# A change to a kernel

A Trainium2 kernel in Tile for eight cores. Each change is traced through the code before it is run; then its result is given, and at the end why.

## The inputs

From the reference program:

~~~python
kernel_name = 'mk_perceiver_d1_seqx_r4_dbbf55'
~~~

The reference program's inputs, by name, type and shape, before any split over the cores:

~~~text
x: bfloat16 [32, 64, 256]
ctx_1024: bfloat16 [32, 1601, 256]
L0_xattn_Wq: bfloat16 [256, 256]
L0_xattn_bq: bfloat16 [256]
L0_xattn_Wk: bfloat16 [256, 256]
L0_xattn_bk: bfloat16 [256]
L0_xattn_Wv: bfloat16 [256, 256]
L0_xattn_bv: bfloat16 [256]
L0_xattn_gamma: bfloat16 [256]
L0_xattn_beta: bfloat16 [256]
L0_attn_w_kv: bfloat16 [256, 512]
L0_attn_w_q: bfloat16 [128, 256]
L0_attn_b_q: bfloat16 [128]
L0_attn_w_out: bfloat16 [256, 256]
L0_attn_b_out: bfloat16 [256]
L0_ffn_router_w: bfloat16 [16, 256]
L0_ffn_router_bias: bfloat16 [16]
L0_ffn_up_proj: bfloat16 [16, 256, 128]
L0_ffn_gate_proj: bfloat16 [16, 256, 128]
L0_ffn_down_proj: bfloat16 [16, 128, 256]
L0_ffn_sh_gate: bfloat16 [256, 256]
L0_ffn_sh_up: bfloat16 [256, 256]
L0_ffn_sh_down: bfloat16 [256, 256]
~~~

## The kernel

This version passes the check below. Parts that the changes do not touch are left out, as marked.

~~~python
from concourse import mybir
F32 = mybir.dt.float32
BF = mybir.dt.bfloat16
HF = mybir.dt.float16
AF = mybir.ActivationFunctionType
ALU = mybir.AluOpType
AX = mybir.AxisListType
EPS = 1e-5
NK = 1601
# ... lines 10 to 15 stand in the diff
    return {"x": (every, None, None), "ctx_1024": (every, None, None)}
def kernel(tc, ins, outs):
    nc = tc.nc
    out = outs[0]
    groups = [list(range(8))]
    with (
        tc.sbuf_pool(name="const", bufs=1) as cp,
        tc.sbuf_pool(name="work", bufs=2) as wp,
    ):
        x1r = [cp.tile([128, 256], F32, name=f"x1r{t}") for t in range(2)]
        evt = cp.tile([32, 8, 8, 256], BF, name="evt")
        ev = [evt[t * 16:t * 16 + 16] for t in range(2)]
        with tc.collective(
            replica_groups=groups,
            shared_outs=[x1r[0][:], x1r[1][:], evt[:]],
            sems=5,
        ) as cc:
            with tc.manual_schedule(engines=MANUAL):
                body(tc, nc, ins, out, cp, wp, x1r, ev, cc)
def body(tc, nc, ins, out, cp, wp, x1r, ev, cc):
    x, ctx = ins["x"], ins["ctx_1024"]
    def rows2(ap):
        return ap.rearrange("(h p) f -> p h f", p=128)
    def load(name, shape, view, eng=None):
        t = cp.tile(shape, BF, name="w_" + name)
        (eng or nc.sync).dma_start(out=t[:], in_=view)
# ... lines 42 to 51 stand in the diff
    bq = load("bq", [128, 2], ins["L0_xattn_bq"].rearrange("(h p) -> p h", p=128), nc.scalar)
    nc.scalar.preload_act_table_set("natural_log_exp_and_others")
    C = {}
    CT = cp.tile([TAIL, 4, 256], BF, name="CT")
    def load_ctx(b, k):
        C[b, k] = cp.tile([128, 4, 256], BF, name=f"C{b}_{k}")
        v = ctx[b, 0:1536, :].rearrange("(p t) d -> p t d", t=12)
        nc.sync.dma_start(out=C[b, k][:], in_=v[:, k * 4:k * 4 + 4, :])
    def key_tile(b, i):
        return C[b, i // 4][:, i % 4] if i < 12 else CT[:, b]
    for k in range(3):
        load_ctx(0, k)
        load_ctx(2, k)
    nc.sync.dma_start(out=CT[:], in_=ctx[:, 1536:NK, :].rearrange("b k d -> k b d"))
    for k in range(3):
        load_ctx(1, k)
        load_ctx(3, k)
    wv = load("v", [128, 2, 256], rows2(ins["L0_xattn_Wv"]))
    bv = bcast("v", ins["L0_xattn_bv"], 256)
    gam = bcast("gam", ins["L0_xattn_gamma"], 256)
# ... lines 72 to 78 stand in the diff
    rw = load("rw", [16, 256], ins["L0_ffn_router_w"][:, :])
    rb = bcast("rb", ins["L0_ffn_router_bias"], 16)
    shg = load("shg", [128, 2, 256], rows2(ins["L0_ffn_sh_gate"]))
    shu = load("shu", [128, 2, 256], rows2(ins["L0_ffn_sh_up"]))
    shd = load("shd", [128, 2, 256], rows2(ins["L0_ffn_sh_down"]))
    gate, up, down = [], [], []
    gv = ins["L0_ffn_gate_proj"].rearrange("k (p i) e -> p k i e", i=2)
    uv = ins["L0_ffn_up_proj"].rearrange("k (p i) e -> p k i e", i=2)
    dv_ = ins["L0_ffn_down_proj"].rearrange("k e d -> e k d")
    for q in range(2):
        s = slice(q * 8, q * 8 + 8)
        gate.append(load(f"gate{q}", [128, 8, 2, 128], gv[:, s]))
        up.append(load(f"up{q}", [128, 8, 2, 128], uv[:, s]))
        down.append(load(f"down{q}", [128, 8, 256], dv_[:, s]))
    eps = cp.tile([128, 1], F32, name="eps")
    nc.vector.memset(eps[:], EPS)
    mhalf = cp.tile([128, 1], F32, name="mhalf")
    nc.vector.memset(mhalf[:], -0.5)
    zz = cp.tile([128, 512], BF, name="zz")
    nc.vector.memset(zz[:], 0.0)
    idf = cp.tile([128, 128], F32, name="idf")
    idb = cp.tile([128, 128], BF, name="idb")
    nc.gpsimd.memset(idf[:], 1.0)
    nc.gpsimd.affine_select(
        out=idf[:], in_=idf[:], compare_op=ALU.is_equal, fill=0.0, base=0,
        pattern=[[-1, 128]], channel_multiplier=1,
    )
    nc.vector.tensor_copy(idb[:], idf[:])
    idh = cp.tile([128, 128], HF, name="idh")
    nc.vector.tensor_copy(idh[:], idf[:])
# ... lines 109 to 124 left out
    sel = cp.tile([128, 16, 128], BF, name="sel")
    cbT = cp.tile([128, 128], BF, name="cbT")
    cbT1 = cp.tile([16, 128], BF, name="cbT1")
    cB = cp.tile([128, 16, 128], BF, name="cB")
    cB_dram = tc.dram_tile([16, 128], BF, name="cB_dram")
    at = [cp.tile([128, 16, 32], HF, name=f"at{a}") for a in range(2)]
    Vm = cp.tile([128, 8, 4, 4, 16], HF, name="Vm")
    Wr = [cp.tile([128, 8, 32], BF, name=f"wr{t}") for t in range(2)]
# ... lines 133 to 139 left out
    def flat(ap):
        return ap.rearrange("p a b -> p (a b)")
    class Norm:
        def __init__(self, src, pool_pow=False):
            self.st = wp.tile([128, 6], F32, name="st")
            self.mv = wp.tile([128, 2], F32, name="mv")
            self.rs = wp.tile([128, 1], F32, name="rs", bufs=4)
            self.src, self.pool_pow = src, pool_pow
        def stats(self):
            self.moments()
            self.rstd()
        def moments(self):
            nc.vector.bn_stats(out=self.st[:], in_=self.src)
            nc.vector.bn_aggr(out=self.mv[:], in_=self.st[:])
        def rstd(self):
            if self.pool_pow:
                nc.vector.tensor_scalar(
                    out=self.rs[:], in0=self.mv[:, 1:2], scalar1=EPS, scalar2=None, op0=ALU.add
                )
                nc.gpsimd.tensor_tensor(out=self.rs[:], in0=self.rs[:], in1=mhalf[:], op=ALU.pow)
            else:
                nc.scalar.activation(self.rs[:], self.mv[:, 1:2], AF.Ln, bias=eps[:])
                nc.scalar.activation(self.rs[:], self.rs[:], AF.Exp, scale=-0.5)
        def high(self, hi, eng=None):
            (eng or nc.vector).tensor_scalar(
                out=hi, in0=self.src, scalar1=self.mv[:, 0:1], scalar2=self.rs[:],
                op0=ALU.subtract, op1=ALU.mult,
            )
    with (
# ... lines 169 to 175 stand in the diff
        def ftile():
            return pm.tile([128, 512], F32, name="mm")
        def warm(n, p):
            for _ in range(n):
                nc.tensor.matmul(p[:], lhsT=zz[:, 0:128], rhs=zz[:], start=True, stop=True)
        def copy(eng, dst, src):
# ... lines 182 to 386 stand in the diff
            out=mask4[:].unsqueeze(2), in0=m16v[:, :, 0:1], in1=m16v[:, :, 1:2], op=ALU.add
        )
        woP = cp.tile([128, 2, 256], BF, name="woP")
        for o in range(2):
            nc.gpsimd.tensor_copy(
                woP[:, o, :].rearrange("p (h v) -> p h v", h=16),
# ... lines 393 to 399 stand in the diff
        )
        wx = cp.tile([P17, 2, 8, 16], BF, name="wx")
        for t in range(2):
            nc.gpsimd.tensor_copy(wx[:, t], wkv[:, t:32:2].unsqueeze(1).to_broadcast([P17, 8, 16]))
        wqT = cp.tile([128, 2, 128], BF, name="wqT")
        wqTp = cp.tile([128, 2, 128], BF, name="wqTp")
        rT = cp.tile([128, 2, 16], BF, name="rT")
        def prep_q():
            p = btile()
            for h in range(2):
                nc.tensor.transpose(p[:, h * 128:h * 128 + 128], w_q[:, h * 128:h * 128 + 128], idb[:])
                nc.tensor.transpose(
                    p[:, 256 + h * 16:256 + h * 16 + 16], rw[:, h:256:2], idb[0:16, 0:16]
                )
            nc.scalar.copy(flat(wqT[:]), p[:, 0:256])
            nc.scalar.copy(flat(rT[:]), p[:, 256:288])
            nc.gpsimd.tensor_copy(
                wqTp[:].rearrange("p h (a e) -> p h a e", a=16),
# ... lines 418 to 423 stand in the diff
                nc.tensor.matmul(
# ... lines 425 to 436 stand in the diff
            for c in range(2):
                for r_ in range(2):
                    o = c * 256 + r_ * 128
                    cols = src[:, r_, c:256:2] if interleaved else src[:, r_, c * 128:c * 128 + 128]
# ... lines 441 to 482 stand in the diff
        x1h = [cp.tile([128, 256], BF, name=f"x1h{t}") for t in range(2)]
        x1l = [cp.tile([128, 256], BF, name=f"x1l{t}") for t in range(2)]
        qs = [cp.tile([128, 8, 2, 16], F32, name="qs")]
        def X_T(t, eng):
            p = htile()
            for h in range(2):
                nc.tensor.transpose(p[:, h * 128:h * 128 + 128], Xh[t][:, h * 128:h * 128 + 128], idh[:])
            copy(eng, flat(XT[t][:]), p[:, 0:256])
        def q_proj(t):
            for h in range(2):
                nc.tensor.matmul(
                    (pq, pq1)[t][:, 0:128], lhsT=wqT[:, h, :], rhs=XT[t][:, h, :],
                    start=(h == 0), stop=(h == 1),
                )
        def q_out(t):
            nc.scalar.activation(
                qs[0][:, :, t, :], (pq, pq1)[t][:, 0:128].rearrange("p (j m) -> p j m", j=8),
                AF.Identity, bias=bq4[:], scale=0.25,
            )
        def u_proj(t):
            for h in range(2):
                nc.tensor.matmul(
# ... lines 505 to 528 stand in the diff
        pu = ps2.tile([128, 2, 256], F32, name="pu")
        pq = ps2.tile([128, 512], F32, name="pq")
# ... lines 531 to 547 stand in the diff
        u_proj(0)
        n2[1].moments()
        n2[1].rstd()
        for t in range(2):
            nc.tensor.matmul(pk[:, 0:136], lhsT=bqp[:], rhs=flat(Wb[t][:]), start=(t == 0), stop=False)
        X_T(0, "A")
        n2[1].high(Xh[1][:])
        for t in range(2):
            nc.gpsimd.tensor_tensor(out=x1b[t][:], in0=x1r[t][:], in1=bout[:], op=ALU.add)
            nc.gpsimd.tensor_copy(x1h[t][:], x1b[t][:])
            nc.gpsimd.tensor_tensor(out=x1l[t][:], in0=x1b[t][:], in1=x1h[t][:], op=ALU.subtract)
        u_proj(1)
        U = cp.tile([128, 2, 136], HF, name="U")
        nc.vector.tensor_copy(U[:], pu[:, :, 0:136])
        X_T(1, "A")
        q_proj(0)
        q_out(0)
        for h in range(2):
            nc.tensor.matmul(pk[:, 0:136], lhsT=wqTp[:, h, :], rhs=U[:, h, :], start=False, stop=(h == 1))
        q_proj(1)
        pv = ftile()
        for b in range(8):
            for t in range(2):
                for j in range(4):
                    nc.tensor.matmul(
# ... lines 573 to 576 left out
        Km = [cp.tile([128, 4, 4, P17], F32, name=f"Km{a}") for a in range(2)]
        pkv = pk[:, 0:136].rearrange("p (b k) -> p b k", b=8)
        q_out(1)
        for a in range(2):
            nc.vector.tensor_tensor(
                out=Km[a][:], in0=pkv[:, a * 4:a * 4 + 4].unsqueeze(2).to_broadcast([128, 4, 4, P17]),
                in1=mask4[:].unsqueeze(1).unsqueeze(3).to_broadcast([128, 4, 4, P17]), op=ALU.mult,
            )
        def v_out(j):
            copy(
                "A", Vm[j * 32:j * 32 + 32, :, :, j, :],
# ... lines 588 to 592 left out
        ps3_cm = tc.psum_pool(name="ps3", bufs=1)
# ... lines 594 to 596 left out
        for b in range(8):
            for g in range(4):
                r0 = 32 * (b % 4)
                c0 = g * 512 + (b // 4) * 68
                nc.tensor.matmul(
                    s4[r0:r0 + 32, c0:c0 + 68],
# ... lines 603 to 606 left out
        pw_ = ftile()
        warm(9, pw_)
        e = [wp.tile([128, 16, P17], F32, name="e") for a in range(2)]
        for a in range(2):
            sv = s4v[:, :, a * 68:a * 68 + 68].rearrange("p g (h k) -> p g h k", k=P17)
            mx = wp.tile([128, 16], F32, name="mx")
            nc.vector.tensor_reduce(
                out=mx[:].rearrange("p (g h) -> p g h", g=4), in_=sv, axis=AX.X, op=ALU.max
            )
            nc.vector.tensor_tensor(
                out=e[a][:].rearrange("p (g h) k -> p g h k", g=4), in0=sv,
                in1=mx[:].rearrange("p (g h) -> p g h", g=4).unsqueeze(3).to_broadcast([128, 4, 4, P17]),
                op=ALU.subtract,
            )
            nc.scalar.activation(e[a][:], e[a][:], AF.Exp)
# ... lines 622 to 624 left out
        aT = [cp.tile([128, 4, 128], HF, name=f"aT{a}") for a in range(2)]
        with (
            tc.psum_pool(name="psg", bufs=3) as pg_,
            tc.psum_pool(name="pso", bufs=1) as po_,
        ):
            oT = [cp.tile([128, 2, 8, 16], HF, name=f"oT{h}") for h in range(2)]
            po = [pg_.tile([128, 512], F32, name="gu") for h in range(2)]
            def probs(a):
                sm = wp.tile([128, 16], F32, name="sm")
                nc.vector.tensor_reduce(out=sm[:], in_=e[a][:], axis=AX.X, op=ALU.add)
                nc.vector.reciprocal(sm[:], sm[:])
                nc.vector.tensor_tensor(
                    out=at[a][:, :, 0:P17], in0=e[a][:],
                    in1=sm[:].unsqueeze(2).to_broadcast([128, 16, P17]), op=ALU.mult,
                )
                p = htile()
                for g in range(4):
                    nc.tensor.transpose(
                        p[:, g * 128:g * 128 + 128], flat(at[a][:, g * 4:g * 4 + 4, :]), idh[:]
                    )
                return p
            def heads(a, p, eng):
                copy(eng, flat(aT[a][:]), p[:, 0:512])
                for b in range(4):
                    for g in range(4):
                        r0 = 64 * (g % 2)
                        nc.tensor.matmul(
                            po[g // 2][r0:r0 + 64, a * 128 + b * 32:a * 128 + b * 32 + 32],
                            lhsT=flat(Vm[:, a * 4 + b, g]),
# ... lines 654 to 656 left out
            X3 = [cp.tile([128, 2, 128], HF, name=f"X3{t}") for t in range(2)]
            X3T = [cp.tile([128, 2, 128], HF, name=f"X3T{t}") for t in range(2)]
            cb = [cp.tile([128, 16], BF, name=f"cb{t}") for t in range(2)]
            py, n3, pt3, rt = [None] * 2, [None] * 2, [None] * 2, [dict() for _ in range(2)]
            def residual_in(t):
                py[t] = ftile()
                for n, src in enumerate((x1h, x1l)):
                    nc.tensor.matmul(
                        py[t][:, 0:256], lhsT=idb[:], rhs=src[t][:], start=(n == 0), stop=False
# ... lines 666 to 675 left out
            heads(0, pa0, "A")
            residual_in(1)
            heads(1, pa1, "D")
            for h in range(2):
                copy(
                    "DA"[h], oT[h][:], po[h][:, 0:256].rearrange("p (j t m) -> p t j m", j=8, t=2),
                )
            def norm3a(t):
                n3[t] = Norm(py[t][:, 0:256], pool_pow=True)
                n3[t].stats()
            def norm3b(t):
                nc.vector.tensor_scalar(
                    out=X3[t][:].rearrange("p i d -> p d i"),
                    in0=py[t][:, 0:256].rearrange("p (d i) -> p d i", i=2),
                    scalar1=n3[t].mv[:, 0:1], scalar2=n3[t].rs[:], op0=ALU.subtract, op1=ALU.mult,
                )
            def X3_T(t):
                pt3[t] = htile()
                for i in range(2):
                    nc.tensor.transpose(pt3[t][:, i * 128:i * 128 + 128], X3[t][:, i, :], idh[:])
            def X3_hi(t):
                nc.scalar.copy(flat(X3T[t][:]), pt3[t][:, 0:256])
            def route_mm(t):
                rt[t]["pl"] = pl = btile()[:].bitcast(F32)
                nc.tensor.matmul(pl[:, 0:16], lhsT=sel[:, 0, :], rhs=rb[:], start=True, stop=False)
# ... lines 701 to 704 left out
            def route_a(t):
                lg = rt[t]["pl"][:, 0:16]
                rt[t]["m8"] = m8 = wp.tile([128, 8], F32, name="m8")
                rt[t]["nb"] = nb = wp.tile([128, 1], F32, name="nb")
                nc.vector.max(m8[:], lg)
                nc.vector.tensor_scalar(
                    out=nb[:], in0=m8[:, 0:1], scalar1=m8[:, 1:2], scalar2=-0.5,
                    op0=ALU.add, op1=ALU.mult,
                )
            def route_b(t):
                lg = rt[t]["pl"][:, 0:16]
                rt[t]["th"] = th = wp.tile([128, 16], F32, name="thr")
                nc.scalar.activation(th[:], lg, AF.Tanh, bias=rt[t]["nb"][:])
            def route_c(t):
                lg = rt[t]["pl"][:, 0:16]
                top = wp.tile([128, 16], F32, name="top")
                nc.vector.tensor_scalar(
                    out=top[:], in0=lg, scalar1=rt[t]["m8"][:, 1:2], scalar2=0.5,
                    op0=ALU.is_ge, op1=ALU.mult,
                )
                nc.vector.scalar_tensor_tensor(
                    out=cb[t][:], in0=rt[t]["th"][:], scalar=1.0, in1=top[:], op0=ALU.add, op1=ALU.mult
                )
            def comb_T(t):
                pb = btile()
                nc.tensor.transpose(pb[0:16, 0:128], cb[t][:], idb[:])
                if t == 0:
                    nc.vector.tensor_copy(cbT[0:16, :], pb[0:16, 0:128])
                else:
                    nc.vector.tensor_copy(cbT1[:], pb[0:16, 0:128])
                    nc.sync.dma_start(out=cB_dram[:], in_=cbT1[:])
                    nc.sync.dma_start(
                        out=flat(cB[:]), in_=cB_dram[:].flatten().partition_broadcast(128)
                    )
            dst = out.rearrange("(m t) (s j) d -> t m s j d", t=2, j=8)
            accs = [po_.tile([128, 512], F32, name="acc"), None]
# ... lines 741 to 743 left out
            def gate_up(i):
# ... lines 745 to 747 left out
                for u in range(2):
                    k = kp * 2 + u
                    e_ = k - 2
                    for w in range(2):
                        for c in range(2):
                            if kp == 0:
                                lhs = (shgT, shuT)[w][:, c, k * 128:k * 128 + 128]
# ... lines 755 to 761 left out
            def silu(i):
                ths[i] = th = wp.tile([128, 256], BF, name="th", bufs=3)
                nc.scalar.activation(th[:], pgs[i][:, 0:256], AF.Silu)
            def gated(i):
                hus[i] = hu = wp.tile([128, 256], BF, name="hu", bufs=6)
                nc.vector.tensor_tensor(out=hu[:], in0=ths[i][:], in1=pgs[i][:, 256:512], op=ALU.mult)
# ... lines 768 to 771 left out
            def weigh(i):
# ... lines 773 to 776 left out
                hcs[i] = hc = wp.tile([128, 256], BF, name="hc", bufs=4)
                if t == 1:
                    nc.vector.tensor_tensor(
                        out=hc[:], in0=hus[i][:], in1=flat(cB[:, kp * 2 - 2:kp * 2, :]), op=ALU.mult
                    )
                    return
                pc = ftile()
                for u in range(2):
                    nc.tensor.matmul(
                        pc[:, u * 128:u * 128 + 128], lhsT=sel[:, kp * 2 + u - 2, :],
                        rhs=cbT[:], start=True, stop=True,
                    )
                nc.vector.tensor_tensor(out=hc[:], in0=hus[i][:], in1=pc[:, 0:256], op=ALU.mult)
            def down_proj(i):
                t, kp = step(i)
                first, last = i % 9 == 0, i % 9 == 8
                if first and t == 1:
                    accs[1] = ftile()
                for u in range(2):
                    k = kp * 2 + u
                    rhs = shdT[:, k, :] if kp == 0 else down[(k - 2) // 8][:, (k - 2) % 8, :]
                    nc.tensor.matmul(
                        accs[t][:, 0:256], lhsT=hcs[i][:, u * 128:u * 128 + 128], rhs=rhs,
                        start=(first and u == 0), stop=(last and u == 1),
                    )
                if not last:
                    return
                for p0, n, sem in ((0, 128, 2),) if t == 0 else ((0, 64, 3), (64, 64, 4)):
                    rows, js = slice(p0, p0 + n), slice(p0 // 16, (p0 + n) // 16)
                    y = wp.tile([128, 256], BF, name=f"y{p0}")
                    nc.vector.tensor_tensor(
                        out=y[rows], in0=accs[t][rows, 0:256], in1=x2[t][rows], op=ALU.add
                    )
                    land = ev[t][:, :, js, :]
                    inc = cc.remote_dma_broadcast_einops(
                        land, y[rows], remote_sem=cc.sems[sem], repeat="R (j m) d -> S m R j d",
                        sizes={"m": 16},
                    )
                    cc.wait_inc(cc.sems[sem], inc, acquire=[land])
                    (nc.scalar if p0 else nc.sync).dma_start(out=dst[t][:, :, js, :], in_=land)
# ... lines 817 to 819 left out
            warm(4, accs[0])
# ... lines 821 to 829 left out
            nc.scalar.copy(x2[0][:], py[0][:, 0:256])
# ... lines 831 to 875 left out
~~~

## The check

Each version is built for the chip and then run in the instruction-level simulator with its race detector on. The run must end, and the outputs must be finite and agree with the reference within bounds. A version can fail by a data race, a semaphore race, a deadlock, NaN or inf, wrong values, a read of memory that it has not written, or a refusal by the build. The simulator fills memory that was never written with NaN and refuses most reads of bytes that still belong to an earlier tile. Tile gives a tile its slot at its first write; tiles of one tag take their slots in the order in which the code first writes them, while other ready work may be reordered; a deadlock over slots is found when the kernel is built.

## Change 1, to the kernel above

~~~diff
--- before.py
+++ after.py
@@ -10,6 +10,16 @@
 NT = 13
 TAIL = NK - 12 * 128
 P17 = 17
+STAGE1 = """
+wkT:P T00:P xh0:D xh1:D wkTe:A xT0:P E00:D T20:P xe0:A E20:D xT1:P T01:P xe1:A T21:P
+E01:D q0:P E21:D q1:P qe0:A T02:P qe1:D T22:P E02:D p0:P p1:P pe0:A T03:P T10:P pe1:A
+E03:D E22:A S01:P E10:D S00:P M01:D S02:P M00:D T30:P M02:D S03:P T31:P E30:A M03:D
+T11:P N0:D E31:D X01:A T32:P E11:D X00:A T12:P E32:D S11:P X02:A E12:D S10:P X03:A S12:P
+M10:D T13:P PT00:P E13:D PT02:P M12:D PE00:A S13:P PT01:P M11:D C00:P X12:A M13:D N1:D
+PE01:D X10:A PT12:P PE02:D C01:P PE12:D X11:A C02:P sm0:D d1:D X13:A PT10:P ch0:A PT11:P
+al:A pr0:P PE10:A sm1:D C12:P PE11:A ra0:D C10:P chB:A C11:P rc0:D rs0:A prB:P chA:A
+rb0:D prA:P rA1:D ra1:D rc1:D rs1:A rb1:D
+"""
 MANUAL = {mybir.EngineType.PE, mybir.EngineType.Activation, mybir.EngineType.DVE}
 def input_shard_spec():
     every = ("core_a", "core_b", "hbm")
@@ -42,10 +52,10 @@
         return t
     def bcast(name, ap, n):
         return load("b" + name, [128, n], ap[:].partition_broadcast(128))
-    xt = cp.tile([128, 2, 256], BF, name="xt")
-    for l in range(2):
+    xt = [cp.tile([128, 256], BF, name=f"xt{t}") for t in range(2)]
+    for t in range(2):
         nc.sync.dma_start(
-            out=xt[l * 64:l * 64 + 64, :, :], in_=x[2 * l:2 * l + 2].rearrange("t q d -> q t d")
+            out=xt[t][:], in_=x.rearrange("(l t) q d -> t l q d", t=2)[t]
         )
     wk = load("k", [128, 2, 256], rows2(ins["L0_xattn_Wk"]), nc.scalar)
     wq = load("q", [128, 2, 256], rows2(ins["L0_xattn_Wq"]), nc.scalar)
@@ -72,7 +82,6 @@
     bet = bcast("bet", ins["L0_xattn_beta"], 256)
     w_q = load("wq2", [128, 256], ins["L0_attn_w_q"][:, :])
     wkv = load("wkv", [P17, 32], ins["L0_attn_w_kv"][0:P17, 0:32])
-    bq2 = load("bq2", [128, 1], ins["L0_attn_b_q"].rearrange("(p o) -> p o", o=1))
     bq2b = bcast("q2", ins["L0_attn_b_q"], 128)
     w_out = load("wout", [128, 2, 256], rows2(ins["L0_attn_w_out"]))
     bout = bcast("out", ins["L0_attn_b_out"], 256)
@@ -169,7 +178,11 @@
         tc.psum_pool(name="pstr", bufs=2) as ptr,
         tc.psum_pool(name="psm", bufs=2) as pm,
     ):
+        turn = [0]
         def btile():
+            turn[0] += 1
+            if turn[0] % 3 == 0 and turn[0] < 1000:
+                return ps1.tile([128, 1024], BF, name="x")
             return ptr.tile([128, 1024], BF, name="tr")
         def htile():
             return btile()[:].bitcast(HF)
@@ -182,205 +195,250 @@
             (nc.vector.tensor_copy if eng == "D" else nc.scalar.copy)(dst, src)
         ps1_cm = tc.psum_pool(name="ps1", bufs=1)
         ps1 = ps1_cm.__enter__()
-        SP4 = [(0, 512), (512, 1024), (1024, 1536), (1536, NK)]
-        cTk = {}
-        def stile(c):
-            return ps1.tile([128, 512], F32, name=f"s{c}")[:].bitcast(BF)
-        def ctx_T(b, k, eng, p=None):
-            p = btile() if p is None else p
-            for i in range(4):
-                n = k * 4 + i
-                for h in range(2):
-                    o = (h * 4 + i) * 128
-                    src = key_tile(b, n)
-                    nc.tensor.transpose(p[:, o:o + 128], src[:, h * 128:h * 128 + 128], idb[:])
-            t = cp.tile([128, 2, 512], BF, name=f"cT{b}_{k}")
-            copy(eng, flat(t[:]), p[:])
-            cTk[b, k] = t
-        def ctx_T_tail(b0, b1, eng):
-            p = btile()
-            t = cp.tile([128, 2, 2, TAIL], BF, name=f"cTt{b0}")
-            for n, b in enumerate((b0, b1)):
-                for h in range(2):
-                    o = (n * 2 + h) * 128
-                    nc.tensor.transpose(
-                        p[:, o:o + TAIL], CT[:, b, h * 128:h * 128 + 128], idb[0:TAIL, 0:TAIL]
-                    )
-            copy(
-                eng, t[:].rearrange("p b h c -> p (b h) c"),
-                p[:, 0:512].rearrange("p (b c) -> p b c", b=4)[:, :, 0:TAIL],
-            )
-            cTk[b0, 3] = t[:, 0]
-            cTk[b1, 3] = t[:, 1]
-        st = [dict() for _ in range(2)]
-        def scores(t, c):
-            s = st[t]
-            if c == 0:
-                s["s"] = {}
-                s["mx"] = wp.tile([128, 4], F32, name="mx4")
-            c0, c1 = SP4[c]
-            n_ = c1 - c0
-            ps = ps1.tile([128, 512], F32, name=f"s{c}")
-            s["s"][c] = ps
-            for h in range(2):
-                for bi in range(2):
-                    nc.tensor.matmul(
-                        ps[bi * 64:bi * 64 + 64, 0:n_],
-                        lhsT=qp[h][:, t * 128 + bi * 64:t * 128 + bi * 64 + 64],
-                        rhs=cTk[t + 2 * bi, c][:, h, :], start=(h == 0), stop=(h == 1),
-                    )
-        def chunk_max(t, c):
-            n_ = SP4[c][1] - SP4[c][0]
-            s = st[t]
-            nc.vector.tensor_reduce(
-                out=s["mx"][:, c:c + 1], in_=s["s"][c][:, 0:n_], axis=AX.X, op=ALU.max
-            )
-        def softmax(t):
-            s = st[t]
-            nmx = wp.tile([128, 1], F32, name="nmx")
-            s["sm4"] = sm4 = wp.tile([128, 4], F32, name="sm4")
-            nc.vector.tensor_reduce(out=nmx[:], in_=s["mx"][:], axis=AX.X, op=ALU.max, negate=True)
-            s["P"] = []
-            for c, (c0, c1) in enumerate(SP4):
-                pb = wp.tile([128, 512], HF, name=f"P{c}", bufs=1)
-                s["P"].append(pb)
-                nc.scalar.activation(
-                    pb[:, 0:c1 - c0], s["s"][c][:, 0:c1 - c0], AF.Exp, bias=nmx[:],
-                    accum_out=sm4[:, c:c + 1],
-                )
-        PTS = ((0, 4), (4, 8), (8, 13))
-        def probs_T(t, k):
-            s = st[t]
-            k0, k1 = PTS[k]
-            p = htile()
-            PT = wp.tile([128, 5, 128], HF, name=f"PT{k}", bufs=1)
-            s.setdefault("PT", []).append(PT)
-            for i in range(k0, k1):
-                n = 128 if i < 12 else TAIL
-                nc.tensor.transpose(
-                    p[0:n, (i - k0) * 128:(i - k0) * 128 + 128],
-                    s["P"][i // 4][:, (i % 4) * 128:(i % 4) * 128 + n], idh[:],
-                )
-            nc.vector.tensor_copy(flat(PT[:, 0:4, :]), p[:, 0:512])
-            if k1 == 13:
-                nc.vector.tensor_copy(PT[0:TAIL, 4, :], p[0:TAIL, 512:640])
-        def context(t, k):
-            s = st[t]
-            if k == 0:
-                s["pc"] = ftile()
-            k0, k1 = PTS[k]
-            for h in range(2):
-                for bi in range(2):
-                    b = t + 2 * bi
-                    o = h * 128 + bi * 64
-                    for i in range(k0, k1):
-                        n = 128 if i < 12 else TAIL
-                        src = key_tile(b, i)
-                        nc.tensor.matmul(
-                            s["pc"][:, o:o + 64], lhsT=src[0:n, h * 128:h * 128 + 128],
-                            rhs=s["PT"][k][0:n, i - k0, bi * 64:bi * 64 + 64],
-                            start=(i == 0 and o == 0), stop=(i == NT - 1 and o == 192),
-                        )
-        def context_out(t, eng="A"):
-            s = st[t]
-            s["ch"] = wp.tile([128, 2, 128], HF, name="ch")
-            copy(eng, flat(s["ch"][:]), s["pc"][:, 0:256])
-        def row_sum(t):
-            s = st[t]
-            s["rsum"] = wp.tile([128, 1], F32, name="rsum")
-            nc.vector.tensor_reduce(out=s["rsum"][:], in_=s["sm4"][:], axis=AX.X, op=ALU.add)
-            nc.vector.reciprocal(s["rsum"][:], s["rsum"][:])
-        def project(t):
-            s = st[t]
-            s["pr"] = pr = ftile()
-            for h in range(2):
-                nc.tensor.matmul(
-                    pr[:, 0:256], lhsT=s["ch"][:, h, :], rhs=wv[:, h, :], start=(h == 0), stop=(h == 1)
-                )
-        def residual_a(t):
-            s = st[t]
-            s["r"] = r = wp.tile([128, 256], F32, name="r")
-            nc.vector.scalar_tensor_tensor(
-                out=r[:], in0=s["pr"][:, 0:256], scalar=s["rsum"][:], in1=qb[t][:],
-                op0=ALU.mult, op1=ALU.add,
-            )
-            s["nm"] = Norm(r[:])
-            s["nm"].moments()
-        def residual_scale(t):
-            s = st[t]
-            nc.vector.scalar_tensor_tensor(
-                out=s["r"][:], in0=s["r"][:], scalar=s["nm"].mv[:, 0:1], in1=gam[:],
-                op0=ALU.subtract, op1=ALU.mult,
-            )
-        def residual_b(t):
-            s = st[t]
-            x1 = wp.tile([128, 256], F32, name="x1")
-            nc.vector.scalar_tensor_tensor(
-                out=x1[:], in0=s["r"][:], scalar=s["nm"].rs[:], in1=xb[t][:], op0=ALU.mult, op1=ALU.add
-            )
-            inc = cc.remote_dma_broadcast_einops(
-                x1r[t][:], x1[:], remote_sem=cc.sems[t], rearrange="R (l S j) d -> S (j R l) d",
-                sizes={"l": 2, "j": 8},
-            )
-            cc.wait_inc(cc.sems[t], inc, acquire=[x1r[t][:]])
         pw0 = ftile()
         warm(8, pw0)
-        wkT = cp.tile([128, 2, 256], BF, name="wkT")
-        p = stile(3)
-        for f in range(2):
-            for d in range(2):
-                o = (f * 2 + d) * 128
-                nc.tensor.transpose(p[:, o:o + 128], wk[:, d, f * 128:f * 128 + 128], idb[:])
-        nx = [Norm(xt[:, t, :]) for t in range(2)]
+        CH = [(0, 512), (512, 1024), (1024, 1536), (1536, NK)]
+        nx = [Norm(xt[t][:]) for t in range(2)]
         nx[0].stats()
         nx[1].stats()
         bqf = cp.tile([128, 1], F32, name="bqf")
         nc.vector.tensor_copy(bqf[:], bq[:, 1:2])
+        wkT = cp.tile([128, 2, 256], BF, name="wkT")
         xh = [cp.tile([128, 256], HF, name=f"xh{t}") for t in range(2)]
         xT = [cp.tile([128, 2, 128], HF, name=f"xT{t}") for t in range(2)]
-        nx[0].high(xh[0][:])
-        nx[1].high(xh[1][:])
-        copy("A", flat(wkT[:]), p[:, 0:512])
-        ctx_T(0, 0, "A", stile(2))
-        def x_T(t, eng):
-            p = htile()
+        qT = [cp.tile([128, 256], HF, name=f"qT{f}") for f in range(2)]
+        qp = [cp.tile([128, 256], HF, name=f"qp{d}") for d in range(2)]
+        qb = [cp.tile([128, 256], F32, name=f"qb{t}") for t in range(2)]
+        xb = [cp.tile([128, 256], F32, name=f"xb{t}") for t in range(2)]
+        P, S, PC, PTp, PT = {}, {}, {}, {}, {}
+        cTp, cT = {}, {}
+        def small(name, n=1):
+            return cp.tile([128, n], F32, name=name)
+        mx0, nm0, sm0, tot0 = small("mx0", 4), small("nm0"), small("sm0", 4), small("tot0")
+        mxA, nmA, nmB, smA, smB = small("mxA", 3), small("nmA"), small("nmB"), small("smA", 3), small("smB")
+        dif, alpha, sumA, tot1, w1 = small("dif", 2), small("alpha", 2), small("sumA"), small("tot1"), small("w1", 2)
+        GA = {0: 0, 1: 1, 3: 2}
+        ch = {n: cp.tile([128, 2, 128], HF, name=f"ch{n}") for n in "0AB"}
+        pr, res, nr = {}, {}, {}
+        rB = cp.tile([128, 256], F32, name="rB")
+        KT = {
+            (0, 0): (0, 1, 2, 3), (0, 1): (4, 5, 6, 7), (0, 2): (8, 9, 10, 11, 12),
+            (1, 0): (0, 1, 2, 3), (1, 1): (4, 5, 6, 7, 12), (1, 2): (8, 9, 10, 11),
+        }
+        def f_wkT(e):
+            PTp["wk"] = p = ps1.tile([128, 512], F32, name="s0")[:].bitcast(BF)
+            for f in range(2):
+                for d in range(2):
+                    o = (f * 2 + d) * 128
+                    nc.tensor.transpose(p[:, o:o + 128], wk[:, d, f * 128:f * 128 + 128], idb[:])
+        def f_wkTe(e):
+            copy(e, flat(wkT[:]), PTp["wk"][:, 0:512])
+        def f_xh(e, t):
+            nx[t].high(xh[t][:])
+        def f_xT(e, t):
+            PTp["x", t] = p = htile()
             for h in range(2):
                 nc.tensor.transpose(p[:, h * 128:h * 128 + 128], xh[t][:, h * 128:h * 128 + 128], idh[:])
-            copy(eng, flat(xT[t][:]), p[:, 0:256])
-        x_T(0, "D")
-        x_T(1, "D")
-        ctx_T(2, 0, "D", stile(1))
-        qT = [cp.tile([128, 256], HF, name=f"qT{f}") for f in range(2)]
-        for f in range(2):
-            pq = ftile()
+        def f_xe(e, t):
+            copy(e, flat(xT[t][:]), PTp["x", t][:, 0:256])
+        def f_q(e, f):
+            PTp["q", f] = p = ftile()
             for t in range(2):
                 for h in range(2):
                     nc.tensor.matmul(
-                        pq[:, t * 128:t * 128 + 128], lhsT=wq[:, h, f * 128:f * 128 + 128],
+                        p[:, t * 128:t * 128 + 128], lhsT=wq[:, h, f * 128:f * 128 + 128],
                         rhs=xT[t][:, h, :], start=(h == 0), stop=(h == 1),
                     )
-            if f == 0:
-                nc.scalar.activation(qT[f][:], pq[:, 0:256], AF.Identity, bias=bq[:, f:f + 1])
+        def f_qe(e, f):
+            p = PTp["q", f]
+            if e == "A":
+                nc.scalar.activation(qT[f][:], p[:, 0:256], AF.Identity, bias=bq[:, f:f + 1])
             else:
                 nc.vector.tensor_scalar(
-                    out=qT[f][:], in0=pq[:, 0:256], scalar1=bqf[:], scalar2=None, op0=ALU.add
-                )
-        ctx_T(0, 1, "A")
-        qp = [cp.tile([128, 256], HF, name=f"qp{d}") for d in range(2)]
-        for d in range(2):
-            pq2 = ftile()
+                    out=qT[f][:], in0=p[:, 0:256], scalar1=bqf[:], scalar2=None, op0=ALU.add
+                )
+        def f_p(e, d):
+            PTp["p", d] = p = ftile()
             for f in range(2):
                 nc.tensor.matmul(
-                    pq2[:, 0:256], lhsT=wkT[:, f, d * 128:d * 128 + 128],
+                    p[:, 0:256], lhsT=wkT[:, f, d * 128:d * 128 + 128],
                     rhs=qT[f][:], start=(f == 0), stop=(f == 1),
                 )
-            copy("AD"[d], qp[d][:], pq2[:, 0:256])
-        qb = [cp.tile([128, 256], F32, name=f"qb{t}") for t in range(2)]
-        xb = [cp.tile([128, 256], F32, name=f"xb{t}") for t in range(2)]
+        def f_pe(e, d):
+            copy(e, qp[d][:], PTp["p", d][:, 0:256])
+        def f_T(e, b, k):
+            cTp[b, k] = p = btile()
+            if k == 3:
+                for n in range(2):
+                    for h in range(2):
+                        o = (n * 2 + h) * 128
+                        nc.tensor.transpose(
+                            p[:, o:o + TAIL], CT[:, b + 2 * n, h * 128:h * 128 + 128], idb[0:TAIL, 0:TAIL]
+                        )
+                return
+            for i in range(4):
+                for h in range(2):
+                    o = (h * 4 + i) * 128
+                    nc.tensor.transpose(
+                        p[:, o:o + 128], C[b, k][:, i, h * 128:h * 128 + 128], idb[:]
+                    )
+        def f_E(e, b, k):
+            p = cTp[b, k]
+            if k < 3:
+                t = cT[b, k] = cp.tile([128, 2, 512], BF, name=f"cT{b}_{k}")
+                copy(e, flat(t[:]), p[:])
+                return
+            t = cp.tile([128, 2, 2, TAIL], BF, name=f"cTt{b}")
+            copy(
+                e, t[:].rearrange("p b h c -> p (b h) c"),
+                p[:, 0:512].rearrange("p (b c) -> p b c", b=4)[:, :, 0:TAIL],
+            )
+            cT[b, 3], cT[b + 2, 3] = t[:, 0], t[:, 1]
+        def f_S(e, t, c):
+            if c == 3:
+                PC[t] = ftile()
+                S[t, c] = ps = PC[t][:, 256:256 + TAIL]
+            else:
+                S[t, c] = ps = ps1.tile([128, 512], F32, name=f"s{c}")[:]
+            for h in range(2):
+                for bi in range(2):
+                    nc.tensor.matmul(
+                        ps[bi * 64:bi * 64 + 64, :],
+                        lhsT=qp[h][:, t * 128 + bi * 64:t * 128 + bi * 64 + 64],
+                        rhs=cT[t + 2 * bi, c][:, h, :], start=(h == 0), stop=(h == 1),
+                    )
+        def f_M(e, t, c):
+            if (t, c) == (1, 2):
+                nc.vector.tensor_reduce(out=nmB[:], in_=S[t, c], axis=AX.X, op=ALU.max, negate=True)
+                return
+            dst = mx0[:, c:c + 1] if t == 0 else mxA[:, GA[c]:GA[c] + 1]
+            nc.vector.tensor_reduce(out=dst, in_=S[t, c], axis=AX.X, op=ALU.max)
+        def f_N(e, t):
+            nc.vector.tensor_reduce(
+                out=(nm0, nmA)[t][:], in_=(mx0, mxA)[t][:], axis=AX.X, op=ALU.max, negate=True
+            )
+        def f_X(e, t, c):
+            n = CH[c][1] - CH[c][0]
+            P[t, c] = cp.tile([128, 512], HF, name=f"P{t}_{c}")
+            if t == 0:
+                bias, acc = nm0[:], sm0[:, c:c + 1]
+            elif c == 2:
+                bias, acc = nmB[:], smB[:]
+            else:
+                bias, acc = nmA[:], smA[:, GA[c]:GA[c] + 1]
+            nc.scalar.activation(P[t, c][:, 0:n], S[t, c], AF.Exp, bias=bias, accum_out=acc)
+        def f_PT(e, t, k):
+            PTp[t, k] = p = htile()
+            for n, i in enumerate(KT[t, k]):
+                w = 128 if i < 12 else TAIL
+                nc.tensor.transpose(
+                    p[0:w, n * 128:n * 128 + 128], P[t, i // 4][:, (i % 4) * 128:(i % 4) * 128 + w], idh[:]
+                )
+        def f_PE(e, t, k):
+            PT[t, k] = d = cp.tile([128, 5, 128], HF, name=f"PT{t}_{k}")
+            p = PTp[t, k]
+            copy(e, flat(d[:, 0:4, :]), p[:, 0:512])
+            if len(KT[t, k]) == 5:
+                copy(e, d[0:TAIL, 4, :], p[0:TAIL, 512:640])
+        def f_C(e, t, k):
+            group = (0, 1, 2) if t == 0 else (0, 1) if k < 2 else (2,)
+            if (t, k) == (1, 2):
+                PC["B"] = ps1.tile([128, 512], F32, name="s0")
+            pc = PC["B" if (t, k) == (1, 2) else t]
+            for h in range(2):
+                for bi in range(2):
+                    o = h * 128 + bi * 64
+                    for n, i in enumerate(KT[t, k]):
+                        w = 128 if i < 12 else TAIL
+                        nc.tensor.matmul(
+                            pc[:, o:o + 64], lhsT=key_tile(t + 2 * bi, i)[0:w, h * 128:h * 128 + 128],
+                            rhs=PT[t, k][0:w, n, bi * 64:bi * 64 + 64],
+                            start=(k == group[0] and n == 0 and o == 0),
+                            stop=(k == group[-1] and n == len(KT[t, k]) - 1 and o == 192),
+                        )
+        def f_ch(e, n):
+            copy(e, flat(ch[n][:]), PC[{"0": 0, "A": 1, "B": "B"}[n]][:, 0:256])
+        def f_pr(e, n):
+            pr[n] = ftile() if n == "0" else ps1.tile([128, 512], F32, name={"A": "s1", "B": "s2"}[n])
+            for h in range(2):
+                nc.tensor.matmul(
+                    pr[n][:, 0:256], lhsT=ch[n][:, h, :], rhs=wv[:, h, :], start=(h == 0), stop=(h == 1)
+                )
+        def f_d1(e):
+            for n, m in enumerate((nmA, nmB)):
+                nc.vector.scalar_tensor_tensor(
+                    out=dif[:, n:n + 1], in0=nmA[:], scalar=nmB[:], in1=m[:], op0=ALU.min, op1=ALU.subtract
+                )
+        def f_al(e):
+            nc.scalar.activation(alpha[:], dif[:], AF.Exp)
+        def f_sm(e, t):
+            if t == 0:
+                nc.vector.tensor_reduce(out=tot0[:], in_=sm0[:], axis=AX.X, op=ALU.add)
+                nc.vector.reciprocal(tot0[:], tot0[:])
+                return
+            nc.vector.tensor_reduce(out=sumA[:], in_=smA[:], axis=AX.X, op=ALU.add)
+            nc.vector.tensor_tensor(out=tot1[:], in0=sumA[:], in1=alpha[:, 0:1], op=ALU.mult)
+            nc.vector.scalar_tensor_tensor(
+                out=tot1[:], in0=smB[:], scalar=alpha[:, 1:2], in1=tot1[:], op0=ALU.mult, op1=ALU.add
+            )
+            nc.vector.reciprocal(tot1[:], tot1[:])
+            nc.vector.tensor_scalar(
+                out=w1[:], in0=alpha[:], scalar1=tot1[:], scalar2=None, op0=ALU.mult
+            )
+        def f_rA1(e):
+            nc.vector.scalar_tensor_tensor(
+                out=rB[:], in0=pr["A"][:, 0:256], scalar=w1[:, 0:1], in1=qb[1][:], op0=ALU.mult, op1=ALU.add
+            )
+        def f_ra(e, t):
+            res[t] = r = wp.tile([128, 256], F32, name="r")
+            nc.vector.scalar_tensor_tensor(
+                out=r[:], in0=pr["0B"[t]][:, 0:256], scalar=tot0[:] if t == 0 else w1[:, 1:2],
+                in1=(qb[0], rB)[t][:], op0=ALU.mult, op1=ALU.add,
+            )
+            nr[t] = Norm(r[:])
+            nr[t].moments()
+        def f_rs(e, t):
+            nr[t].rstd()
+        def f_rc(e, t):
+            nc.vector.scalar_tensor_tensor(
+                out=res[t][:], in0=res[t][:], scalar=nr[t].mv[:, 0:1], in1=gam[:],
+                op0=ALU.subtract, op1=ALU.mult,
+            )
+        def f_rb(e, t):
+            x1 = wp.tile([128, 256], F32, name="x1")
+            nc.vector.scalar_tensor_tensor(
+                out=x1[:], in0=res[t][:], scalar=nr[t].rs[:], in1=xb[t][:], op0=ALU.mult, op1=ALU.add
+            )
+            inc = cc.remote_dma_broadcast_einops(
+                x1r[t][:], x1[:], remote_sem=cc.sems[t], rearrange="R (l S j) d -> S (j R l) d",
+                sizes={"l": 2, "j": 8},
+            )
+            cc.wait_inc(cc.sems[t], inc, acquire=[x1r[t][:]])
+        named = dict(
+            wkT=(f_wkT,), wkTe=(f_wkTe,), d1=(f_d1,), al=(f_al,), rA1=(f_rA1,),
+            **{f"ch{n}": (f_ch, n) for n in "0AB"}, **{f"pr{n}": (f_pr, n) for n in "0AB"},
+        )
+        numbered = dict(
+            xh=f_xh, xT=f_xT, xe=f_xe, q=f_q, qe=f_qe, p=f_p, pe=f_pe, T=f_T, E=f_E, S=f_S, M=f_M,
+            N=f_N, X=f_X, PT=f_PT, PE=f_PE, C=f_C, sm=f_sm, ra=f_ra, rs=f_rs, rc=f_rc, rb=f_rb,
+        )
+        def stage1(last=None):
+            for tok in steps:
+                name, e = tok.split(":")
+                if name in named:
+                    f, *a = named[name]
+                else:
+                    stem = name.rstrip("0123456789")
+                    f, a = numbered[stem], [int(c) for c in name[len(stem):]]
+                f(e, *a)
+                if name == last:
+                    return
+        steps = iter(STAGE1.split())
+        stage1("xh1")
         for t in range(2):
             nx[t].high(qb[t][:], nc.gpsimd)
             nc.gpsimd.tensor_tensor(out=qb[t][:], in0=qb[t][:], in1=bv[:], op=ALU.add)
-            nc.gpsimd.tensor_tensor(out=xb[t][:], in0=xt[:, t, :], in1=bet[:], op=ALU.add)
+            nc.gpsimd.tensor_tensor(out=xb[t][:], in0=xt[t][:], in1=bet[:], op=ALU.add)
         m16v = m16[:].rearrange("p (h g) -> p h g", g=4)
         nc.gpsimd.tensor_tensor(out=m16v[:, :, 0:2], in0=m16v[:, :, 0:2], in1=m16v[:, :, 2:4], op=ALU.add)
         nc.gpsimd.tensor_tensor(
@@ -393,7 +451,9 @@
                 w_out[:, o, :].rearrange("p (v h) -> p h v", h=16),
             )
         bq4 = cp.tile([128, 1], F32, name="bq4")
-        nc.gpsimd.tensor_scalar(out=bq4[:], in0=bq2[:], scalar1=0.25, scalar2=None, op0=ALU.mult)
+        bqd = cp.tile([128, 128], F32, name="bqd")
+        nc.gpsimd.tensor_scalar(out=bqd[:], in0=idf[:], scalar1=0.25, scalar2=None, op0=ALU.mult)
+        nc.gpsimd.tensor_tensor(out=bqd[:], in0=bqd[:], in1=bq2b[:], op=ALU.mult)
         bqp = cp.tile([128, 128], BF, name="bqp")
         nc.gpsimd.tensor_copy(
             bqp[:].rearrange("p (a e) -> p a e", a=16), bq2b[:].rearrange("p (e a) -> p a e", a=16)
@@ -418,6 +478,7 @@
                 wqT[:].rearrange("p h (e a) -> p h a e", a=16),
             )
         Wb = [cp.tile([128, 8, P17], BF, name=f"wb{t}") for t in range(2)]
+        wps = cp.tile([128, 64], F32, name="wps")
         def prep_wb():
             pw = btile()[:].bitcast(F32)
             for t in range(2):
@@ -425,12 +486,14 @@
                     pw[:, t * 32:t * 32 + P17], lhsT=flat(wx[:, t]), rhs=idb[0:P17, 0:P17],
                     start=True, stop=True,
                 )
+            nc.scalar.copy(wps[:], pw[:, 0:64])
             for t in range(2):
-                nc.vector.tensor_tensor(
-                    out=Wb[t][:], in0=pw[:, t * 32:t * 32 + P17].unsqueeze(1).to_broadcast([128, 8, P17]),
+                nc.gpsimd.tensor_tensor(
+                    out=Wb[t][:], in0=wps[:, t * 32:t * 32 + P17].unsqueeze(1).to_broadcast([128, 8, P17]),
                     in1=maskj[:].unsqueeze(2).to_broadcast([128, 8, P17]), op=ALU.mult,
                 )
                 nc.gpsimd.tensor_copy(Wr[t][:, :, 0:P17], Wb[t][:])
+            nc.vector.tensor_reduce(out=bq4[:], in_=bqd[:], axis=AX.X, op=ALU.add)
         def transposed(name, src, interleaved, eng):
             dst = cp.tile([128, 2, 256], BF, name=name)
             p = btile()
@@ -441,42 +504,6 @@
                     nc.tensor.transpose(p[:, o:o + 128], cols, idb[:])
             copy(eng, flat(dst[:]), p[:, 0:512])
             return dst
-        ctx_T(2, 1, "D")
-        scores(0, 0)
-        chunk_max(0, 0)
-        ctx_T(0, 2, "A")
-        scores(0, 1)
-        chunk_max(0, 1)
-        ctx_T(2, 2, "D")
-        ctx_T_tail(0, 2, "A")
-        scores(0, 2)
-        scores(0, 3)
-        chunk_max(0, 2)
-        chunk_max(0, 3)
-        ctx_T(1, 0, "A")
-        ctx_T(3, 0, "D")
-        softmax(0)
-        ctx_T_tail(1, 3, "D")
-        ctx_T(1, 1, "D")
-        scores(1, 0)
-        scores(1, 3)
-        ctx_T(3, 1, "D")
-        chunk_max(1, 0)
-        chunk_max(1, 3)
-        probs_T(0, 0)
-        scores(1, 1)
-        context(0, 0)
-        ctx_T(1, 2, "A")
-        chunk_max(1, 1)
-        probs_T(0, 1)
-        ctx_T(3, 2, "D")
-        context(0, 1)
-        scores(1, 2)
-        probs_T(0, 2)
-        chunk_max(1, 2)
-        softmax(1)
-        context(0, 2)
-        prep_wb()
         Xh = [cp.tile([128, 256], HF, name=f"Xh{t}") for t in range(2)]
         XT = [cp.tile([128, 2, 128], HF, name=f"XT{t}") for t in range(2)]
         x1b = [cp.tile([128, 256], F32, name=f"x1b{t}") for t in range(2)]
@@ -505,24 +532,10 @@
                     pu[:, h, 0:136], lhsT=Xh[t][:, h * 128:h * 128 + 128], rhs=flat(Wb[t][:]),
                     start=(t == 0 and h == 0), stop=(t == 1 and h == 1),
                 )
-        probs_T(1, 0)
-        context_out(0, "D")
-        row_sum(0)
-        probs_T(1, 1)
-        project(0)
-        context(1, 0)
-        residual_a(0)
-        probs_T(1, 2)
-        context(1, 1)
-        st[0]["nm"].rstd()
-        residual_scale(0)
-        residual_b(0)
-        context(1, 2)
-        context_out(1)
+        stage1()
+        prep_wb()
         prep_q()
-        row_sum(1)
-        warm(1, st[1]["s"][0])
-        shgT = transposed("shgT", shg, True, "A")
+        turn[0] = 1000
         ps1_cm.__exit__(None, None, None)
         ps2_cm = tc.psum_pool(name="ps2", bufs=1)
         ps2 = ps2_cm.__enter__()
@@ -531,17 +544,11 @@
         pk = ps2.tile([128, 512], F32, name="pk")
         pq1 = ps2.tile([128, 512], F32, name="pq1")
         pw_ = pq1
-        project(1)
-        warm(2, pw_)
+        shgT = transposed("shgT", shg, True, "A")
         shuT = transposed("shuT", shu, True, "A")
-        residual_a(1)
-        st[1]["nm"].rstd()
-        residual_scale(1)
-        residual_b(1)
         shdT = transposed("shdT", shd, False, "A")
-        warm(1, pw_)
         woT = transposed("woT", woP, False, "A")
-        warm(7, pw_)
+        warm(6, pw_)
         n2 = [Norm(x1r[t][:]) for t in range(2)]
         n2[0].stats()
         n2[0].high(Xh[0][:])
~~~

### Trace

**1. Hunks in diff order.**
- `STAGE1`: 107 tokens that fix the stage-1 order.
- `xt`: one [128,2,256] tile becomes two [128,256] tiles, with a new DMA view of `x`.
- `bq2` load dropped.
- `btile`: every third call takes the new tag `x` in `ps1`; `turn` counts the calls.
- Big hunk: the old helpers become `f_*` functions. Tags are `s0`, `s1`, `s2`, `x`, `mm`, `tr`. Batch pair 1 gets a split softmax, with groups A (chunks 0, 1, 3) and B (chunk 2).
- `bq4` is now built from `bqd`.
- `prep_wb` gains `wps`, a Pool multiply and a reduce into `bq4`.
- Old call sequences removed; `stage1()`, `prep_wb()` and `prep_q()` run before `ps1` closes.

**2. `xt` load.** The view "(l t) q d -> t l q d" indexed at [t] is [2,64,256] against a [128,256] destination. Element order agrees: partition l*64+q receives x[2l+t], as before. Both sides hold 32768 elements. Whether differing ranks are accepted is not stated in the Trainium skill, so a small doubt remains.

**3. PSUM budget.** `ptr` 2 + `pm` 2 + `ps1` (`s0`, `s1`, `s2`, `x`) 4 = 8 banks of 2 KiB. A [128,1024] BF tile is exactly one bank. The sum fits.

**4. Slots of `tr` and `x`: could a first write precede an earlier tile's last read in program order?** The calls number T00=1, xT0=2, T20=3(x), xT1=4, T01=5, T21=6(x), T02=7, T22=8, T03=9(x), T10=10, T30=11, T31=12(x), T11=13, T32=14, T12=15(x), T13=16, PT00=17, PT02=18(x), PT01=19, PT12=20, PT10=21(x), PT11=22, `prep_wb`=23, `prep_q`=24(x).
- First `tr` reuse: xT1 follows E00, and T01 follows xe0.
- Middle: T13 follows E11, PT00 follows E32, PT01 follows E13.
- Last: PT12 follows PE00, PT11 follows PE01, `prep_wb` follows PE12.
- `x`: T21 after E20, T03 after E21, T31 after E03, T12 after E31, PT02 after E12, PT10 after PE02, `prep_q` after PE10.

Every slot is drained earlier in program order, so no cycle arises. `turn[0] = 1000` then keeps later calls out of the closed pool.

**5. Slots of `s*` and `mm`.**
- `s0`: wkT, S00 (after wkTe), S10 (after X00), C12 (after X10).
- `s1`: S01, S11 (after X01), prA (after X11).
- `s2`: S02, S12 (after X02), prB (after X12).
- `mm`: `pw0`, q0, q1, p0 (after qe0), p1 (after qe1), PC0 at S03 (after pe0), PC1 at S13 (after pe1), pr0 (after ch0).

These are consistent too.

**6. Does the shared PC bank lose data?** `S[t, c] = ps = PC[t][:, 256:256 + TAIL]` shares a bank with the context sums. X03 precedes C00 and X13 precedes C10, and both S groups are complete by then. The first C matmul has `start` at o=0, n=0, k=group[0]. Per the Trainium skill's PSUM page this clears the bits of the bank on the written quadrants but not the data. The other o columns then overwrite first and add afterwards. C10 then C11 form group A. C12 sits alone in `s0`, with its own start because group[0]=2.

**7. Producers before consumers.** PT00 reads P0_0 (X00 earlier). PT02 reads P0_2 and P0_3 (X02, X03). PT11 reads P1_1 and P1_3 (X11, X13 earlier). PT12 needs only X12. C00, C01 and C02 each follow their PE copy. chB follows C12, and chA follows C11. `rc0` precedes `rs0`, but it uses only `mv` from `moments()` in ra0, while `rs` is first read in rb0.

**8. Merge arithmetic.** `dif` column n is min(nmA,nmB) - m, which is maxA or maxB minus the total maximum. `alpha` is its exponential; `tot1` = 1/(sumA*alpha0 + smB*alpha1); `w1` = alpha*tot1. rA1 adds w1[0]*prA to qb[1], and ra1 adds w1[1]*prB. The formula is the exact two-group softmax.

**9. `bq4`.** `bqd` = 0.25 * identity * `bq2b`. Its row sum is 0.25*b_q[p], written in `prep_wb` before `q_out` reads it. All Pool operands are in SBUF. That is legal.

**10. `prep_wb`: which PSUM bytes does the new copy read?** The writes are
`pw[:, t * 32:t * 32 + P17], lhsT=flat(wx[:, t]), rhs=idb[0:P17, 0:P17]`
for t=0 and 1, with P17=17. Float32 columns 0–16 and 32–48 are written, 34 columns in all. The added line is `nc.scalar.copy(wps[:], pw[:, 0:64])`, which reads columns 0–63. Columns 17–31 and 49–63 (bytes 68–127 and 196–255 of each partition) have no writer in this tile.

**11. Could something else have filled those columns under this tile?** `pw = btile()[:].bitcast(F32)` is call 23, a fresh `tr` tile. Its slot is the one PT12 used, whose transposes wrote fp16 columns 0–511, so those bytes still hold the PT12 tile's data. No memset or wider matmul into `pw` stands between. A `start=True` matmul clears bits over the bank, but by the Trainium skill's PSUM page the unwritten bytes keep their old data. The removed multiply read only `pw[:, t * 32:t * 32 + P17]`, so the earlier code never touched these columns. That the later Pool multiply uses only the 17 good columns of `wps` does not undo the ScalarE read. The simulator refuses most reads of an earlier tile's bytes, so the suspicion stands.

**12. Remaining places.** The Wb multiply on Pool reads `wps` and `maskj` in SBUF. `prep_q` reads p[:, 0:256] and p[:, 256:288], fully covered by its transposes. `f_E` for tails reads only the 65 written columns per block. `f_PE` reads 512 written columns plus rows 0–64 of the fifth block. SBUF growth is roughly 10 KiB and a total cannot be formed with lines left out.

**13. Weighing.** The copy of 64 columns, of which 34 are written, occurs on every schedule and on every core. The `xt` shape question could refuse the build, but nothing printed makes that certain. Slots, order and arithmetic of stage 1 hold. The forecast is a run that builds, goes through stage 1, and is stopped at `nc.scalar.copy(wps[:], pw[:, 0:64])` for reading bytes that this tile never wrote.

Verdict before the run: it reads memory that it has not written, or goes out of bounds (chance of passing: 5 in 100).

### Result

The version read memory that it had not written, or went out of bounds.

~~~text
concourse.bass_interp.WorkerFailure: Worker process crashed during simulation: 1 (exit code 1), 2 (exit code 1), 3 (exit code 1), 4 (exit code 1), 5 (exit code 1), 6 (exit code 1), 7 (exit code 1), 8 (exit code 1)
Worker 1 raised RuntimeError: Attempt to read data for psum tensor tr_779 (id: 41) accessed memory that's potentially conflicting with
- tr_609 (line 186, id: 34)
(The other workers' errors are in this exception's `raised`, and on stderr.)
~~~

## Trying a fix

Steps 10 and 11 found it: likely `tr_779` is the tile `pw` of `prep_wb`, and `tr_609`, made at line 186 by `return ptr.tile(...)`, the earlier owner of its slot. The copy has to read only columns 0 to 16 and 32 to 48.

~~~diff
--- before.py
+++ after.py
@@ -487,6 +487,6 @@
                     start=True, stop=True,
                 )
-            nc.scalar.copy(wps[:], pw[:, 0:64])
             for t in range(2):
+                nc.scalar.copy(wps[:, t * 32:t * 32 + P17], pw[:, t * 32:t * 32 + P17])
                 nc.gpsimd.tensor_tensor(
                     out=Wb[t][:], in0=wps[:, t * 32:t * 32 + P17].unsqueeze(1).to_broadcast([128, 8, P17]),
~~~

Each ScalarE copy now reads exactly the 17 columns that one matmul wrote, and the Pool multiply reads exactly those 17 columns of `wps`. No tile is added; one more ScalarE instruction enters the manual order, before its consumers. The other printed PSUM reads of stage 1 stay within written columns. The crash may have hidden a later fault in the exchange or the tail, which leaves a moderate doubt. Chance of passing: 86 in 100.

The patched version passed the check.

The run confirms that narrowing the copy is enough for the check, and that no later fault was hidden behind it; the patched version was not run on a chip. It is a cure: the unwritten columns are no longer read, and the gaps of `wps` have no reader. The single ScalarE copy becomes two; no other part of the change is given up. The printed lines show no second place to mend.

## Why change 1 failed

The deciding rule is that most reads of bytes still belonging to an earlier tile are refused, this ScalarE copy's among them, whatever becomes of the copied values. It comes from the check's description and the message. Before the change, the Vector multiply was protected because it read only the 17 written columns for each `t`.

On a chip the harm looks absent (not run). The skill's PSUM page says unwritten bytes keep their old data, readable by ScalarE, and the later Pool multiply takes only `wps[:, t * 32:t * 32 + P17]`. The stale columns are never used, so only the checker objects.

The trace in hindsight. Steps 10 and 11 decided it, and both hold: the mismatch between columns read and columns written, and the slot inherited from `PT12`'s tile. Counting the printed PSUM tiles in order of creation, with `pw0` as the first, makes `PT12`'s tile number 34 and `pw` number 41, which are the two ids in the message. The 107 tokens, the 24 `btile` calls and the byte ranges 68–127 and 196–255 recount correctly.

Two open doubts are settled for the tools: the differing ranks of the `xt` view in step 2 and the SBUF total left unformed in step 12. The failing version reached simulation, and the patched version, which changes neither, passed.

To carry over. When a change widens what an instruction reads of a tile, as when sliced reads are merged into one wide copy, compare the bytes read with those that this tile's writers wrote: gaps in a reused slot still belong to the earlier tile, and the check refuses most such reads even if the copied junk is never used.
